# A change to a kernel

A Trainium2 kernel in Tile for eight cores. Each change is traced through the code before it is run; then its result is given, and at the end why.

## The inputs

From the reference program:

~~~python
kernel_name = 'mk_vit_tower_cls_d1_tok_img768_r4_ffe6b0'
~~~

The reference program's inputs, by name, type and shape, before any split over the cores:

~~~text
x: bfloat16 [8, 3, 128, 128]
cls_tok: bfloat16 [1, 1, 192]
L0_tok_W: bfloat16 [768, 192]
L0_tok_b: bfloat16 [192]
L0_tok_positions: bfloat16 [1, 192, 14, 14]
L0_tok_cls_embedding: bfloat16 [1, 1, 192]
L0_attn_Wqr: bfloat16 [192, 192]
L0_attn_Wqi: bfloat16 [192, 192]
L0_attn_Wkr: bfloat16 [192, 192]
L0_attn_Wki: bfloat16 [192, 192]
L0_attn_Wv: bfloat16 [192, 192]
L0_ffn_attn_q: bfloat16 [4, 192, 768]
L0_ffn_attn_k: bfloat16 [4, 192, 768]
L0_ffn_attn_v: bfloat16 [4, 192, 768]
L0_ffn_attn_o: bfloat16 [4, 768, 192]
L0_ffn_ffn_wi: bfloat16 [4, 192, 768]
L0_ffn_ffn_wo: bfloat16 [4, 768, 192]
L0_ffn_ln1: bfloat16 [4, 192]
L0_ffn_ln2: bfloat16 [4, 192]
L0_ffn_ln_f: bfloat16 [192]
L0_ffn_rel_emb: bfloat16 [32, 12]
L0_ffn_gate_w: bfloat16 [2, 192, 8]
L0_ffn_moe_w1: bfloat16 [2, 8, 192, 768]
L0_ffn_moe_w2: bfloat16 [2, 8, 768, 192]
~~~

## The kernel

This version passes the check below.

~~~python
import ml_dtypes
import numpy as np
import concourse.bass as bass
from concourse import mybir
BF = mybir.dt.bfloat16
F32 = mybir.dt.float32
AF = mybir.ActivationFunctionType
OP = mybir.AluOpType
AX = mybir.AxisListType
ET = mybir.EngineType
N = 66
D = 192
H = 12
L = 4
E = 8
FF = 768
NEG_BUCKETS = [0, 1, 2, 3, 4, 5, 6, 7, 8, 8, 8, 8, 9, 9, 9, 9, 10, 10, 10, 10, 10, 10, 10] + [11] * 9 + [12] * 14 + [13] * 18 + [14] * 2
POS_BUCKETS = [0] + [b + 16 for b in NEG_BUCKETS[1:]]
def input_shard_spec():
    return {"x": (("core_a", "core_b", "hbm"), None, None, None)}
def _consts():
    oh = np.zeros((32, 262), np.float32)
    for i in range(131):
        d = i - 65
        b = POS_BUCKETS[d] if d >= 0 else NEG_BUCKETS[-d]
        oh[b, i] = 1.0
        oh[b, 131 + 130 - i] = 1.0
    c = np.zeros((128, 268), np.float32)
    c[:, 0:128] = np.eye(128)
    for j in range(N):
        c[j, 128 + N - 1 - j] = 1.0
    c[0, 194] = 1.0
    c[1, 195] = 1.0
    c[2, 196 : 194 + N] = 1.0
    c[0:N, 260:268] = np.arange(8)
    return c.astype(ml_dtypes.bfloat16), oh.astype(ml_dtypes.bfloat16)
def kernel(tc, ins, outs):
    nc = tc.nc
    out = outs[0]
    cst_np, oh_np = _consts()
    cst_d = nc.inline_tensor(cst_np, name="cst")
    oh_d = nc.inline_tensor(oh_np, name="oh")
    idf_d = nc.inline_tensor(np.eye(96, 128, dtype=np.float32), name="idf")
    scr = nc.dram_tensor("bias_scr", [12, 262], BF)
    with (
        tc.tile_pool(name="w", bufs=1) as wp,
        tc.tile_pool(name="lw", bufs=3) as lwp,
        tc.tile_pool(name="mw", bufs=8) as mwp,
        tc.tile_pool(name="sb", bufs=2) as sp,
        tc.tile_pool(name="ph", bufs=1, space=bass.MemoryType.PSUM) as php,
        tc.tile_pool(name="pa", bufs=7, space=bass.MemoryType.PSUM) as pap,
    ):
        with tc.manual_schedule(engines={ET.PE, ET.Activation, ET.DVE, ET.Pool, ET.SP}):
            mine = _body(tc, nc, ins, scr, cst_d, oh_d, idf_d, wp, lwp, mwp, sp, php, pap)
        every = mwp.tile([33, 8, 2 * D], BF, name="every", tag="w1")
        with tc.collective(replica_groups=[list(range(8))], shared_outs=[every[:]], sems=1) as cc:
            (recv,) = cc.sems
            inc = cc.remote_dma_broadcast_einops(every[:], mine[:], remote_sem=recv, repeat="R p f -> S p R f")
            cc.wait_inc(recv, inc, acquire=[every[:]])
        nc.sync.dma_start(out=out[:, :, :].rearrange("r (p s) f -> p r (s f)", s=2), in_=every[:])
def _body(tc, nc, ins, scr, cst_d, oh_d, idf_d, wp, lwp, mwp, sp, php, pap):
    V, S, G, T = nc.vector, nc.scalar, nc.gpsimd, nc.tensor
    def ps(shape, dt=F32):
        return pap.tile(shape, dt, name="pa", tag="pa")
    def wt(shape, name, dt=BF):
        return wp.tile(shape, dt, name=name)
    def st(shape, name, dt=F32):
        return sp.tile(shape, dt, name=name, tag=name)
    def mm(o, lhsT, rhs, start=False, stop=True):
        T.matmul(o, lhsT, rhs, start=start, stop=stop, skip_group_check=True)
    x2 = lwp.tile([96, 2, FF], BF, name="x2", tag="wv")[:].rearrange("p a b -> p (a b)")
    xin = ins["x"]
    def load_x(r, c, eng):
        eng.dma_start(
            out=x2[r * 48 + c * 16 : r * 48 + (c + 1) * 16, 8 - 8 * r : 1032 - 8 * r].rearrange("p (a w) -> p a w", a=8),
            in_=xin[0, c, :, :].rearrange("(a i) w -> i a w", i=16),
        )
    wtok_t = wt([96, 8 * D + 32], "wtok")
    wtok = wtok_t[:, 0 : 8 * D].rearrange("p (j d) -> p j d", d=D)
    wtv = ins["L0_tok_W"][:, :].rearrange("(p r j) d -> r p (j d)", j=8, r=2)
    cst = wt([128, 268], "cst_sb")
    posf = wt([96, 2, 14, 14], "posf")
    rows = wt([3, D], "rows")
    relb = wt([32, H], "relb")
    oh = wt([32, 262], "oh_sb")
    lnr = wt([9, D], "lnr")
    idf = wt([96, 128], "idf_sb", F32)
    aw = {nm: wt([96, 2, D], "aw" + nm) for nm in ("Wqr", "Wqi", "Wkr", "Wki", "Wv")}
    def load_aw(nm, eng):
        pat = "(c p) d -> p c d" if nm == "Wv" else "(p c) d -> p c d"
        eng.dma_start(out=aw[nm][:], in_=ins["L0_attn_" + nm][:, :].rearrange(pat, p=96))
    nc.sync.dma_start(out=wtok_t[:, 0 : 8 * D], in_=wtv)
    load_x(0, 2, G)
    load_x(1, 2, G)
    for c in range(2):
        load_x(0, c, nc.scalar)
        load_x(1, c, nc.sync)
    nc.sync.dma_start(out=posf[:], in_=ins["L0_tok_positions"][0].rearrange("(c p) a b -> p c a b", p=96))
    nc.scalar.dma_start(out=cst[:], in_=cst_d[:])
    G.dma_start(out=rows[0:1, :], in_=ins["cls_tok"][0, :, :])
    G.dma_start(out=rows[1:2, :], in_=ins["L0_tok_cls_embedding"][0, :, :])
    G.dma_start(out=rows[2:3, :], in_=ins["L0_tok_b"][:].unsqueeze(0))
    load_aw("Wkr", nc.sync)
    load_aw("Wki", nc.sync)
    load_aw("Wqr", nc.sync)
    load_aw("Wqi", nc.sync)
    load_aw("Wv", nc.sync)
    S.preload_act_table_set("natural_log_exp_and_others")
    G.dma_start(out=relb[:], in_=ins["L0_ffn_rel_emb"][:, :])
    G.dma_start(out=oh[:], in_=oh_d[:])
    G.dma_start(out=lnr[0:4, :], in_=ins["L0_ffn_ln1"][:, :])
    G.dma_start(out=lnr[4:8, :], in_=ins["L0_ffn_ln2"][:, :])
    G.dma_start(out=lnr[8:9, :], in_=ins["L0_ffn_ln_f"][:].unsqueeze(0))
    gw = {}
    def late_loads():
        G.dma_start(out=idf[:], in_=idf_d[:])
        for m in range(2):
            gw[2 * m + 1] = wt([96, 2, E], f"gw{m}")
            G.dma_start(out=gw[2 * m + 1][:], in_=ins["L0_ffn_gate_w"][m].rearrange("(c p) e -> p c e", p=96))
    wq, wk, wv, wo, wi, wf = [], [], [], [], [], []
    w1, w2 = {}, {}
    biasR = wt([N, H, N], "biasR")
    biasT = wt([N, H, N], "biasT")
    tb = wt([12, 262], "tb")
    def padded(pool, name, tag, n):
        t = pool.tile([128, n + 32], BF, name=name, tag=tag)
        G.memset(t[:, n : n + 32], 0.0)
        return t
    def load_layer(l):
        for lst, nm, key in ((wq, "wq", "attn_q"), (wk, "wk", "attn_k"), (wv, "wv", "attn_v")):
            t = lwp.tile([96, 2, FF], BF, name=f"{nm}{l}", tag=nm)
            nc.sync.dma_start(out=t[:], in_=ins["L0_ffn_" + key][l].rearrange("(c p) f -> p c f", p=96))
            lst.append(t)
        t = padded(lwp, f"wo{l}", "wo", 6 * D)
        nc.sync.dma_start(out=t[:, 0 : 6 * D].rearrange("p (t d) -> p t d", d=D), in_=ins["L0_ffn_attn_o"][l].rearrange("(t p) d -> p t d", p=128))
        wo.append(t)
        if l == 0:
            nc.sync.dma_start(out=scr[:, :], in_=tb[:])
        t = lwp.tile([96, 2, FF], BF, name=f"wi{l}", tag="wi")
        nc.sync.dma_start(out=t[:], in_=ins["L0_ffn_ffn_wi"][l].rearrange("(c p) f -> p c f", p=96))
        wi.append(t)
        t = padded(lwp, f"wf{l}", "wf", 6 * D)
        nc.sync.dma_start(out=t[:, 0 : 6 * D].rearrange("p (t x) -> p t x", t=3), in_=ins["L0_ffn_ffn_wo"][l].rearrange("(t p s) d -> p t (s d)", p=128, s=2))
        wf.append(t)
        if l == 0:
            scr_t = scr[:, :].tensor
            nc.sync.dma_start(out=biasR[:], in_=bass.AP(scr_t, 0, [[1, N], [262, H], [1, N]]))
            nc.sync.dma_start(out=biasT[:], in_=bass.AP(scr_t, 131, [[1, N], [262, H], [1, N]]))
    def load_moe(l):
        m = l // 2
        w1[l], w2[l] = [], []
        for e in range(0, E, 2):
            a = mwp.tile([96, 2, 2, FF], BF, name=f"w1_{m}_{e}", tag="w1")
            b = padded(mwp, f"w2_{m}_{e}", "w2", 12 * D)
            nc.sync.dma_start(out=a[:], in_=ins["L0_ffn_moe_w1"][m, e : e + 2].rearrange("e (c p) f -> p e c f", p=96))
            nc.sync.dma_start(out=b[:, 0 : 12 * D].rearrange("p (e t x) -> p e t x", e=2, t=3), in_=ins["L0_ffn_moe_w2"][m, e : e + 2].rearrange("e (t p s) d -> p e t (s d)", p=128, s=2))
            w1[l] += [a[:, 0], a[:, 1]]
            w2[l] += [b[:, 0 : 6 * D + 32], b[:, 6 * D : 12 * D + 32]]
    ident = cst[:, 0:128]
    i66 = cst[0:N, 0:N]
    i96 = cst[0:96, 0:96]
    anti = cst[0:N, 128 : 128 + N]
    sel = cst[0:3, 194 : 194 + N]
    ones_t = wt([128, 512], "ones")
    V.memset(ones_t[:], 1.0)
    ones = ones_t[0:96, 0:128]
    def bank():
        return ps([128, 512])
    def warm(n, t=None):
        t = t or bank()
        for _ in range(n):
            T.matmul(t[:], ones_t[:, 0:128], ones_t[:], start=True, stop=True)
    epst = {}
    for e_ in (1e-5, 1e-6, 1e-11):
        t = wt([128, 1], f"eps{len(epst)}", F32)
        V.memset(t[:], e_)
        epst[e_] = t
    kt0 = wt([128, 3, N], "kt0")
    vm = wt([N, 2, 672], "vm")
    V.memset(vm[:], 0.0)
    V.memset(wtok_t[:, 8 * D :], 0.0)
    ob = wt([N, 672], "ob")
    kbd = [wt([128, 6, 2, N], f"kbd{i}") for i in range(2)]
    vbd = [wt([N, 6, 4, 64], f"vbd{i}") for i in range(2)]
    e01 = wt([N, 2, 128], "e01")
    def late_consts():
        G.memset(ob[:], 0.0)
        G.memset(ob[:].rearrange("p (i w) -> p i w", w=112)[:, :, 0:16], 1.0)
        for i in range(2):
            G.memset(kbd[i][:], 0.0)
            G.memset(vbd[i][:, :, 1:3, :], 0.0)
        G.memset(e01[:], 0.0)
        G.memset(e01[:, 0, 0:64], 1.0)
        G.memset(e01[:, 1, 64:128], 1.0)
    posc = wt([96, 2, 14, 8], "posc")
    pcv = posc[:].rearrange("p c a (b g) -> p (c a) b g", g=4)
    pfv = posf[:].rearrange("p c a (b g) -> p (c a) b g", g=7)
    V.tensor_copy(out=pcv[:, :, :, 0:1], in_=pfv[:, :, :, 0:1])
    V.tensor_copy(out=pcv[:, :, :, 1:4], in_=pfv[:, :, :, 1:6:2])
    def headw(name):
        t = wt([96, 2, H, 32], name)
        return t, t[:].rearrange("p c (t i) w -> p c i t w", i=4)
    wQ1, wQ1v = headw("wQ1")
    wQ2, wQ2v = headw("wQ2")
    wK1, wK1v = headw("wK1")
    wVT = wt([96, 2, D], "wVT")
    def transp(nm):
        tp = ps([96, 2, D], BF)
        for c in range(2):
            for o in range(2):
                dst = tp[:, c, o * 96 : (o + 1) * 96]
                if nm != "Wv":
                    dst = tp[:, c].rearrange("p (h o d) -> p o h d", o=2, d=8)[:, o]
                T.transpose(dst, aw[nm][:, o, c * 96 : (c + 1) * 96], i96)
        return tp, tp[:].rearrange("p c (i t d) -> p c i t d", i=4, d=16)
    hT0_t = php.tile([128, 2, N], F32, name="hT", tag="hT")
    hT0 = hT0_t[0:96]
    warm(8)
    for j in range(8):
        for c in range(2):
            mm(hT0_t[:, c, 2:N], wtok_t[:, j * D + c * 96 : j * D + c * 96 + 128], x2[:, 8 + j : 8 + j + 1009 : 16], start=(j == 0 and c == 0))
    for c in range(2):
        pc = posc[:, c].rearrange("p (b a) g -> p b a g", a=7)
        ho = hT0[:, c, 2:N].rearrange("p (b a g) -> p b a g", a=4, g=8)
        mm(ho[:, :, 0, :], i96, pc[:, :, 0, :])
        mm(ho[:, :, 1:4, :], i96, pc[:, :, 1:6:2, :])
    for c in range(2):
        mm(hT0[:, c, :], rows[:, c * 96 : (c + 1) * 96], sel)
    def chain(ssum, parts, eps, scale, nm, cols=N):
        lg = st([parts, cols], "lg" + nm)
        S.activation(lg[:], ssum, AF.Ln, bias=epst[eps][0:parts, :], scale=scale)
        rs = st([parts, cols], "rs" + nm)
        S.activation(rs[:], lg[:], AF.Exp, scale=-0.5)
        return rs
    def mean_sub(hb, raw, dt, nm):
        ms = ps([128, N])
        for c in range(2):
            mm(ms[:], ones, hb[:, c, :], start=(c == 0))
        hc = st([96, 2, N], "hc" + nm, dt)
        V.scalar_tensor_tensor(hc[:], ms[0:96, :].unsqueeze(1).to_broadcast([96, 2, N]), -1.0 / D, raw[:], op0=OP.mult, op1=OP.add)
        return hc
    def sumsq(sq):
        ss = ps([128, N])
        for c in range(2):
            mm(ss[:], ones, sq[:, c, :], start=(c == 0))
        return ss
    sqp = wt([96, 2, 128], "sqp")
    V.memset(sqp[:], 0.0)
    def sums(sq_, with_col):
        ss = ps([128, N + 1])
        for c in range(2):
            mm(ss[:, 0:N], ones, sq_[:, c, 0:N], start=(c == 0))
        if with_col:
            for c in range(2):
                mm(ss[:, N : N + 1], sq_[:, c, :], ones[:, 0:1])
        return ss
    raw0 = sp.tile([96, 2, N], F32, name="raw0", tag="raw0", bufs=1)
    hb = st([96, 2, N], "hb", BF)
    V.tensor_copy(out=hb[:], in_=hT0)
    S.copy(raw0[:], hT0)
    def put(eng, dst, lo, src, neg=False):
        for c in range(2):
            o_, i_ = dst[:, c, :, :, lo : lo + 16], src[:, c]
            if neg:
                S.mul(o_, i_, -1.0)
            elif eng is S:
                S.copy(o_, i_)
            else:
                eng.tensor_copy(out=o_, in_=i_)
    _, tkr = transp("Wkr")
    put(V, wK1v, 0, tkr)
    _, tki = transp("Wki")
    put(S, wK1v, 16, tki)
    hcb = mean_sub(hb, raw0, BF, "a")
    wb = bank()
    S.activation(sqp[:, :, 0:N], hcb[:], AF.Square)
    _, tqr = transp("Wqr")
    put(V, wQ1v, 0, tqr)
    _, tqi = transp("Wqi")
    warm(2, wb)
    ss = sums(sqp, True)
    put(V, wQ1v, 16, tqi)
    rs1 = chain(ss[:], 128, 1e-5, 1.0 / D, "m", N + 1)
    rs, rsc = rs1[:, 0:N], rs1[0:N, N : N + 1]
    put(S, wQ2v, 16, tqr, neg=True)
    G.tensor_copy(out=wQ2[:, :, :, 0:16], in_=wQ1[:, :, :, 16:32])
    def proj(w, t, c):
        return w[:, c].rearrange("p h d -> p (h d)")[:, t * 128 : (t + 1) * 128]
    k1p = ps([128, 3, N])
    for t in range(3):
        for c in range(2):
            mm(k1p[:, t, :], proj(wK1, t, c), hcb[:, c, :], start=(t == 0 and c == 0))
    V.tensor_tensor(kt0[:], k1p[:], rs.unsqueeze(1).to_broadcast([128, 3, N]), op=OP.mult)
    q12 = wt([128, 6, N], "q12")
    for i, w in enumerate((wQ1, wQ2)):
        qp_ = ps([128, 3, N])
        if i == 1:
            warm(3, wb)
        for t in range(3):
            for c in range(2):
                mm(qp_[:, t, :], proj(w, t, c), hcb[:, c, :], start=(t == 0 and c == 0))
        S.copy(q12[:, 3 * i : 3 * i + 3, :], qp_[:])
    tb_ps = ps([12, 262])
    T.matmul(tb_ps[:], relb[:], oh[:], start=True, stop=True)
    S.copy(tb[:], tb_ps[:])
    load_layer(0)
    load_layer(1)
    load_moe(1)
    load_layer(2)
    late_loads()
    late_consts()
    tp, _ = transp("Wv")
    V.tensor_copy(out=wVT[:], in_=tp[:])
    lnw_f = wt([96, 2, 9], "lnw_f", F32)
    zt = []
    for g in range(2):
        pr = [ps([N, 2, 3, N]) for _ in range(2)]
        for o in range(2):
            for t in range(3):
                for i_ in range(2):
                    r = slice((2 * g + i_) * 32, (2 * g + i_) * 32 + 32)
                    mm(pr[i_][:, o, t, :], q12[r, 3 * o + t, :], kt0[r, t, :], start=(o == 0 and t == 0))
        z = st([N, 2, 3, N], "s2")
        for i_ in range(2):
            s1 = st([N, 2, 3, N], "s1")
            S.activation(s1[:], pr[i_][:], AF.Square, scale=rsc)
            V.scalar_tensor_tensor(z[:, i_], s1[:, 0], 1.6e-17, s1[:, 1], op0=OP.max, op1=OP.add)
        zt.append(z[:].rearrange("p i t q -> p (i t) q"))
        if g == 0:
            v0p = ps([N, D])
            for c in range(2):
                mm(v0p[:], hcb[:, c, :], wVT[:, c, :], start=(c == 0))
            for c in range(2):
                V.tensor_scalar_mul(
                    vm[:, c, :].rearrange("p (i w) -> p i w", w=112)[:, :, 0:16],
                    v0p[:, c * 96 : (c + 1) * 96].rearrange("p (i d) -> p i d", d=16),
                    rsc,
                )
    lzs, mxl, sds = [], [], []
    for g in range(2):
        lz = st([N, 6, N], "s1")
        S.activation(lz[:], zt[g], AF.Ln, scale=0.0625)
        ml = st([N, 6], "ml")
        V.tensor_reduce(ml[:], lz[:], axis=AX.X, op=OP.max)
        lzs.append(lz)
        mxl.append(ml)
    for g in range(2):
        S.activation(zt[g], lzs[g][:], AF.Exp, scale=0.5)
        mx = st([N, 6], "mx")
        S.activation(mx[:], mxl[g][:], AF.Exp, scale=0.5)
        sd = st([N, 6, N], "sd", BF)
        V.tensor_tensor(sd[:], zt[g], mx[:].unsqueeze(2).to_broadcast([N, 6, N]), op=OP.subtract)
        sds.append(sd)
    wb = bank()
    warm(13, wb)
    lnp = ps([96, 2, 10], BF)
    for c in range(2):
        T.transpose(lnp[:, c, 0:9], lnr[:, c * 96 : (c + 1) * 96], ident[0:9, 0:9])
    V.tensor_copy(out=lnw_f[:], in_=lnp[:, :, 0:9])
    iota8 = wt([N, 8], "iota8", F32)
    V.tensor_copy(out=iota8[:], in_=cst[0:N, 260:268])
    h1 = wt([96, 2, N], "h1", F32)
    hb = st([96, 2, N], "hb", BF)
    tqs = []
    for g in range(2):
        tq = ps([N, 6, N], BF)
        for j in range(6):
            T.transpose(tq[:, j, :], sds[g][:, j, :], i66)
        tqs.append(tq)
        warm(1, wb)
    pts = []
    for g in range(2):
        pt = st([N, 6, N], "pt", BF)
        S.activation(pt[:], tqs[g][:], AF.Exp)
        pts.append(pt)
    cns = []
    for g in range(2):
        pt = pts[g]
        sm = ps([128, N])
        for j in range(6):
            mm(sm[:], ob[:, j * 96 : j * 96 + 128], pt[:, j, :], start=(j == 0))
        cx = ps([128, N])
        for j in range(6):
            mm(cx[:], vm[:, g, j * 96 : j * 96 + 128], pt[:, j, :], start=(j == 0))
        lg = st([96, N], "lg0")
        S.activation(lg[:], sm[0:96, :], AF.Ln)
        rc = st([96, N], "rc0")
        S.activation(rc[:], lg[:], AF.Exp, scale=-1.0)
        cn = st([96, N], "cn0")
        V.tensor_tensor(cn[:], cx[0:96, :], rc[:], op=OP.mult)
        cns.append(cn)
    for g in range(2):
        V.tensor_tensor(hb[:, g, :], cns[g][:], raw0[:, g, :], op=OP.add)
        G.tensor_tensor(h1[:, g, :], cns[g][:], raw0[:, g, :], op=OP.add)
    warm(3, wb)
    hc = mean_sub(hb, h1, F32, "b")
    hT_t = php.tile([128, 2, N], F32, name="hT", tag="hT")
    hT = hT_t[0:96]
    hres = wt([96, 2, N], "hres", F32)
    h1T = wt([33, 2, D], "h1T", F32)
    def lnb(col):
        return lnw_f[:, :, col : col + 1].to_broadcast([96, 2, N])
    def bc(rs, n, parts=128):
        return rs[0:parts, :].unsqueeze(1).to_broadcast([parts, n, N])
    def up(w, nx, t, pst, n_, start):
        for c in range(2):
            mm(pst[:, n_, :], w[:, c, t * 128 : (t + 1) * 128], nx[:, c, :], start=(start and c == 0))
    def upf(w, nx, t, pst, n_, start):
        o = (t // 2) * 256 + t % 2
        for c in range(2):
            mm(pst[:, n_, :], w[:, c, o : o + 255 : 2], nx[:, c, :], start=(start and c == 0))
    def down(w, act, t, n_):
        for c in range(2):
            mm(hT_t[:, c, :], w[:, t * D + c * 96 : t * D + c * 96 + 128], act[:, n_, :])
    def downf(w, act, t, n_):
        for c in range(2):
            o = t * D + c * 96
            mm(hT_t[:, c, :], w[:, o : o + 128], act[:, n_, :])
    for l in range(L):
        src = hc[:] if l == 0 else hT
        kb, vb = kbd[l % 2], vbd[l % 2]
        sq = st([96, 2, N], "sq", BF)
        S.activation(sq[:], src, AF.Square)
        hw = st([96, 2, N], "hw", BF)
        V.tensor_tensor(hw[:], src, lnb(l), op=OP.mult)
        qp0, kp0 = ps([128, 3, N]), ps([128, 3, N])
        sb0 = ps([128, 7, N])
        ss = sb0[:, 6, :]
        sps = [sb0[0:N, 0:6, :], ps([N, 6, N])[:]]
        stp = [ps([N, 6, N]) for _ in range(2)]
        qp1 = ps([128, 3, N])
        for g in range(2):
            mm(sps[g], anti, biasR[:, g * 6 : (g + 1) * 6, :], start=True)
        if l == 0:
            warm(2, wb)
        for c in range(2):
            mm(ss, ones, sq[:, c, :])
        for t in range(3):
            up(wq[l], hw, t, qp0, t, t == 0)
        for t in range(3):
            up(wk[l], hw, t, kp0, t, t == 0)
        for t in range(3):
            up(wq[l], hw, 3 + t, qp1, t, t == 0)
        if l == 0:
            rs = chain(ss, 128, 1e-11, (1.0 + 1e-6) / D, "")
            rln = chain(ss[0:96, :], 96, 1e-5, 1.0 / D, "n")
        else:
            rs = chain(ss, 128, 1e-6, 1.0 / D, "")
        nx = st([96, 2, N], "nx", BF)
        G.tensor_tensor(nx[:], hw[:], bc(rs, 2, 96), op=OP.mult)
        if l == 0:
            G.tensor_tensor(hres[:], hc[:], bc(rln, 2, 96), op=OP.mult)
        q = st([128, 6, N], "q", BF)
        V.tensor_tensor(q[:, 0:3, :], qp0[:], bc(rs, 3), op=OP.mult)
        for hh in range(2):
            hs = slice(hh * 64, (hh + 1) * 64)
            V.tensor_tensor(kb[hs, 0:3, hh, :], kp0[hs], rs[hs, :].unsqueeze(1).to_broadcast([64, 3, N]), op=OP.mult)
        V.tensor_tensor(q[:, 3:6, :], qp1[:], bc(rs, 3), op=OP.mult)
        for g in range(2):
            mm(stp[g][:], anti, biasT[:, g * 6 : (g + 1) * 6, :], start=True)
        kp1 = ps([128, 3, N])
        for t in range(3):
            up(wk[l], nx, 3 + t, kp1, t, t == 0)
        for hh in range(2):
            hs = slice(hh * 64, (hh + 1) * 64)
            S.copy(kb[hs, 3:6, hh, :], kp1[hs])
        def scores(g):
            for j in range(3):
                t = 3 * g + j
                mm(sps[g][:, 2 * j : 2 * j + 2, :], q[:, t, :], kb[:, t])
            for j in range(6):
                h = g * 6 + j
                mm(stp[g][:, j, :], kb[:, h // 2, h % 2, :], q[:, h // 2, :])
            ng = st([N, 6], "ng", BF)
            V.tensor_reduce(ng[:], sps[g], axis=AX.X, op=OP.max, negate=True)
            return ng
        def vproj(f, vp, c):
            mm(vp[:], nx[:, c, :], wv[l][:, c, f * 384 : (f + 1) * 384], start=(c == 0))
        def vevac(f, vp, cp):
            cp(vb[:, f * 3 : (f + 1) * 3, 0:4:3, :], vp[:])
        def probs(g, ng):
            for j in range(6):
                mm(stp[g][:, j, :], ng[:, j : j + 1].to_broadcast([N, N]), i66)
            pt = st([N, 6, N], "pt", BF)
            S.activation(pt[:], stp[g][:], AF.Exp)
            return pt
        ngs = [scores(0), scores(1)]
        vp0 = ps([N, 3, 2, 64])
        vproj(0, vp0, 0)
        pts = [probs(0, ngs[0])]
        vproj(0, vp0, 1)
        pts.append(probs(1, ngs[1]))
        vevac(0, vp0, V.tensor_copy)
        vp1 = ps([N, 3, 2, 64])
        vproj(1, vp1, 0)
        vproj(1, vp1, 1)
        vevac(1, vp1, V.tensor_copy)
        if l == 0:
            T.matmul(hT_t[:], idf[:], hres[:], start=True, stop=True, skip_group_check=True)
        lgs = []
        for g in range(2):
            sm = ps([128, 3, N])
            ptv = pts[g][:].rearrange("p (t a) q -> p t a q", a=2)
            for a in range(2):
                mm(sm[:], e01[:, a, :], ptv[:, :, a, :], start=(a == 0))
            lg = sp.tile([128, 3, N], F32, name="lg2", tag="s1")
            S.activation(lg[:], sm[:], AF.Ln)
            lgs.append(lg)
        css, cxs = [], []
        for g in range(2):
            cx = ps([128, 3, N])
            for j in range(6):
                h = g * 6 + j
                a = h % 2
                mm(cx[:, j // 2, :], vb[:, h // 2, 2 * a : 2 * a + 2, :].rearrange("p a d -> p (a d)"), pts[g][:, j, :], start=(j == 0))
            cxs.append(cx)
        for g in range(2):
            rc = sp.tile([128, 3, N], F32, name="rc2", tag="s2")
            S.activation(rc[:], lgs[g][:], AF.Exp, scale=-1.0)
            cs = st([128, 3, N], "cs", BF)
            V.tensor_tensor(cs[:], cxs[g][:], rc[:], op=OP.mult)
            css.append(cs)
        if l == 2:
            hp_ = ps([33, 2, D])
            for s_ in range(2):
                for c in range(2):
                    T.matmul(hp_[:, s_, c * 96 : (c + 1) * 96], h1[:, c, s_ : N : 2], idf[:, 0:96], start=(s_ == 0 and c == 0), stop=True, skip_group_check=True)
            S.copy(h1T[:], hp_[:])
        wb = bank()
        for g in range(2):
            if g == 0 and l != 2:
                warm(3, wb)
            for j in range(3):
                down(wo[l], css[g], g * 3 + j, j)
        moe = l in (1, 3)
        sq = sqp if moe else st([96, 2, N], "sq", BF)
        S.activation(sq[:, :, 0:N], hT, AF.Square)
        ha = st([128, 6, N], "ha", BF)
        hw = st([96, 2, N], "hw", BF)
        V.tensor_tensor(hw[:], hT, lnb(4 + l), op=OP.mult)
        if not moe:
            ss = ps([128, N])
            hps = [ps([128, 3, N]) for _ in range(2)]
            warm(1, wb)
            for c in range(2):
                mm(ss[:], ones, sq[:, c, :], start=(c == 0))
            for t in range(3):
                upf(wi[l], hw, t, hps[0], t, t == 0)
            rs = chain(ss[:], 128, 1e-6, 1.0 / D, "")
            for t in range(3):
                upf(wi[l], hw, 3 + t, hps[1], t, t == 0)
            for g in range(2):
                V.scalar_tensor_tensor(ha[:, 3 * g : 3 * g + 3, :], hps[g][:, 0:3, :], 0.0, bc(rs, 3), op0=OP.max, op1=OP.mult)
            warm(2, wb)
            for t in range(6):
                downf(wf[l], ha, t, t)
            if l == 0:
                load_layer(3)
                load_moe(3)
            continue
        warm(2, wb)
        ss = sums(sqp, True)
        hps = [ps([128, 3, N]) for _ in range(2)]
        gp = ps([N, E])
        for c in range(2):
            mm(gp[:], hw[:, c, :], gw[l][:, c, :], start=(c == 0))
        for g in range(2):
            for t in range(3):
                upf(wi[l], hw, 3 * g + t, hps[g], t, t == 0)
        rs1 = chain(ss[:], 128, 1e-6, 1.0 / D, "m", N + 1)
        rs, rsc = rs1[:, 0:N], rs1[0:N, N : N + 1]
        nx = st([96, 2, N], "nx", BF)
        t8 = st([N, 8], "t8")
        V.max(t8[:], gp[:])
        dl = st([N, 1], "dl")
        V.tensor_tensor(dl[:], t8[:, 1:2], t8[:, 0:1], op=OP.subtract)
        ix = st([N, 8], "ix", mybir.dt.uint32)
        V.max_index(ix[:], t8[:], gp[:])
        V.tensor_tensor(nx[:], hw[:], bc(rs, 2, 96), op=OP.mult)
        ex = st([N, 1], "ex")
        S.activation(ex[:], dl[:], AF.Exp, scale=rsc)
        S.preload_act_table_set("gelu_and_others")
        ixf = st([N, 2], "ixf")
        G.tensor_copy(out=ixf[:], in_=ix[:, 0:2])
        m0 = st([N, E], "m0")
        G.tensor_scalar(m0[:], iota8[:], ixf[:, 0:1], None, op0=OP.is_equal)
        m1 = st([N, E], "m1")
        G.tensor_scalar(m1[:], iota8[:], ixf[:, 1:2], None, op0=OP.is_equal)
        cwb = sp.tile([128, E, N], BF, name="cwb", tag="cwb", bufs=1)
        cw = st([N, E], "cw", BF)
        ges = {}
        def gelu(e, src):
            ge = sp.tile([128, 6, N], BF, name="ge", tag="ge", bufs=5)
            S.activation(ge[:], src[:], AF.Gelu)
            ges[e] = ge
        def w1mm(e, raw=None):
            hp = ps([128, 6, N])
            for t in range(6):
                upf(w1[l][e], nx if raw is None else raw, t, hp, t, t == 0)
            if raw is None:
                gelu(e, hp)
            return hp
        def w2e(e):
            gg = sp.tile([128, 6, N], BF, name="gg", tag="gg", bufs=3)
            V.tensor_tensor(gg[:], ges[e][:], cwb[:, e, :].unsqueeze(1).to_broadcast([128, 6, N]), op=OP.mult)
            for t in range(6):
                downf(w2[l][e], gg, t, t)
        def relu_scaled(g):
            V.scalar_tensor_tensor(ha[:, 3 * g : 3 * g + 3, :], hps[g][:], 0.0, bc(rs, 3), op0=OP.max, op1=OP.mult)
        def cwmm(f):
            cp = ps([128, 4, N])
            for e in range(4):
                mm(cp[:, e, :], cw[:, f * 4 + e : f * 4 + e + 1].to_broadcast([N, 128]), i66, start=(e == 0))
            return cp
        hp0 = w1mm(0, hw)
        w1mm(1)
        relu_scaled(0)
        den = st([N, 1], "den")
        V.tensor_scalar_add(den[:], ex[:], 1.0)
        relu_scaled(1)
        rcp = st([N, 1], "rcp")
        V.reciprocal(rcp[:], den[:])
        cwu = st([N, E], "cwu")
        V.scalar_tensor_tensor(cwu[:], m1[:], ex[:], m0[:], op0=OP.mult, op1=OP.add)
        V.tensor_scalar_mul(cw[:], cwu[:], rcp[:])
        zs = sp.tile([128, 6, N], F32, name="zs", tag="s1")
        V.tensor_tensor(zs[:], hp0[:], bc(rs, 6), op=OP.mult)
        w1mm(2)
        gelu(0, zs)
        for t in range(6):
            downf(wf[l], ha, t, t)
        V.tensor_copy(out=cwb[:, 0:4, :], in_=cwmm(0)[:])
        w1mm(3)
        cp1 = cwmm(1)
        w1mm(4)
        nxt = 5
        for i_, e in enumerate((1, 2, 0, 3, 4, 5, 6, 7)):
            w2e(e)
            if i_ == 1:
                V.tensor_copy(out=cwb[:, 4:8, :], in_=cp1[:])
            if i_ >= 1 and nxt < E:
                w1mm(nxt)
                nxt += 1
                if nxt == E:
                    S.preload_act_table_set("natural_log_exp_and_others")
    sq = st([96, 2, N], "sq", BF)
    S.activation(sq[:], hT, AF.Square)
    fo = sp.tile([96, 2, N], BF, name="fo", tag="fb")
    V.tensor_tensor(fo[:], hT, lnb(8), op=OP.mult)
    ss = ps([33, 2])
    for s_ in range(2):
        for c in range(2):
            mm(ss[:, s_ : s_ + 1], sq[:, c, s_ : N : 2], ones[:, 0:1], start=(s_ == 0 and c == 0))
    ot = ps([33, 2, D], BF)
    for s_ in range(2):
        for c in range(2):
            T.transpose(ot[:, s_, c * 96 : (c + 1) * 96], fo[:, c, s_ : N : 2], i96)
    rs = chain(ss[:], 33, 1e-6, 1.0 / D, "f", 2)
    mine = wt([33, 2 * D], "mine")
    for s_ in range(2):
        V.scalar_tensor_tensor(mine[:, s_ * D : (s_ + 1) * D], ot[:, s_, :], rs[:, s_ : s_ + 1], h1T[:, s_, :], op0=OP.mult, op1=OP.add)
    return mine
~~~

## The check

Each version is built for the chip and then run in the instruction-level simulator with its race detector on. The run must end, and the outputs must be finite and agree with the reference within bounds. A version can fail by a data race, a semaphore race, a deadlock, NaN or inf, wrong values, a read of memory that it has not written, or a refusal by the build. The simulator fills memory that was never written with NaN and refuses most reads of bytes that still belong to an earlier tile. Tile gives a tile its slot at its first write; tiles of one tag take their slots in the order in which the code first writes them, while other ready work may be reordered; a deadlock over slots is found when the kernel is built. The race detector takes semaphore waits and drains, with what follows from them, as order. Queue order serves between TensorE's matmuls and transposes, except in the row-tile case below; on another engine it does not order a compute instruction's write after an earlier compute instruction's read, whatever the distance. It also counts as data races, when nothing orders them, two engines on one PSUM bank and 32-partition quadrant, reads included; two matmuls from different row tiles of one tiling mode into one bank and quadrant; and two Pool instructions in which different Q7 cores both read or both write the same 16 partitions, the cores being counted from each operand's start partition. A wait on an engine's compute instruction covers its earlier compute instructions. Most reads of SBUF or PSUM bytes last written under another tensor's name are refused, padding included.

## Change 1, to the kernel above

~~~diff
--- before.py
+++ after.py
@@ -171,7 +171,7 @@
         for _ in range(n):
             T.matmul(t[:], ones_t[:, 0:128], ones_t[:], start=True, stop=True)
     epst = {}
-    for e_ in (1e-5, 1e-6, 1e-11):
+    for e_ in (1e-5, 1e-6, 1e-11, 1e-18):
         t = wt([128, 1], f"eps{len(epst)}", F32)
         V.memset(t[:], e_)
         epst[e_] = t
@@ -197,13 +197,14 @@
     pfv = posf[:].rearrange("p c a (b g) -> p (c a) b g", g=7)
     V.tensor_copy(out=pcv[:, :, :, 0:1], in_=pfv[:, :, :, 0:1])
     V.tensor_copy(out=pcv[:, :, :, 1:4], in_=pfv[:, :, :, 1:6:2])
-    def headw(name):
-        t = wt([96, 2, H, 32], name)
-        return t, t[:].rearrange("p c (t i) w -> p c i t w", i=4)
-    wQ1, wQ1v = headw("wQ1")
-    wQ2, wQ2v = headw("wQ2")
-    wK1, wK1v = headw("wK1")
-    wVT = wt([96, 2, D], "wVT")
+    blk0 = mwp.tile([96, 4, 2, 384], BF, name="blk0", tag="w1")
+    def headw(i):
+        t = blk0[:, i].rearrange("p c (h w) -> p c h w", w=32)
+        return t, t.rearrange("p c (t i) w -> p c i t w", i=4)
+    wQ1, wQ1v = headw(0)
+    wQ2, wQ2v = headw(1)
+    wK1, wK1v = headw(2)
+    wVT = blk0[:, 3, :, 0:D]
     def transp(nm):
         tp = ps([96, 2, D], BF)
         for c in range(2):
@@ -271,75 +272,90 @@
     put(V, wK1v, 0, tkr)
     _, tki = transp("Wki")
     put(S, wK1v, 16, tki)
-    hcb = mean_sub(hb, raw0, BF, "a")
+    ms = ps([128, N])
+    for c in range(2):
+        mm(ms[:], ones, hb[:, c, :], start=(c == 0))
+    msb = ms[0:96, :].unsqueeze(1).to_broadcast([96, 2, N])
+    hcb = st([96, 2, N], "hca", BF)
+    V.scalar_tensor_tensor(hcb[:], msb, -1.0 / D, raw0[:], op0=OP.mult, op1=OP.add)
     wb = bank()
     S.activation(sqp[:, :, 0:N], hcb[:], AF.Square)
     _, tqr = transp("Wqr")
     put(V, wQ1v, 0, tqr)
+    put(S, wQ2v, 16, tqr, neg=True)
     _, tqi = transp("Wqi")
     warm(2, wb)
     ss = sums(sqp, True)
     put(V, wQ1v, 16, tqi)
+    G.tensor_copy(out=wQ2[:, :, :, 0:16], in_=wQ1[:, :, :, 16:32])
+    raw0c = sp.tile([96, 2, N], F32, name="raw0c", tag="raw0c", bufs=1)
+    V.scalar_tensor_tensor(raw0c[:], msb, -1.0 / D, raw0[:], op0=OP.mult, op1=OP.add)
     rs1 = chain(ss[:], 128, 1e-5, 1.0 / D, "m", N + 1)
     rs, rsc = rs1[:, 0:N], rs1[0:N, N : N + 1]
-    put(S, wQ2v, 16, tqr, neg=True)
-    G.tensor_copy(out=wQ2[:, :, :, 0:16], in_=wQ1[:, :, :, 16:32])
     def proj(w, t, c):
         return w[:, c].rearrange("p h d -> p (h d)")[:, t * 128 : (t + 1) * 128]
-    k1p = ps([128, 3, N])
-    for t in range(3):
-        for c in range(2):
-            mm(k1p[:, t, :], proj(wK1, t, c), hcb[:, c, :], start=(t == 0 and c == 0))
-    V.tensor_tensor(kt0[:], k1p[:], rs.unsqueeze(1).to_broadcast([128, 3, N]), op=OP.mult)
-    q12 = wt([128, 6, N], "q12")
-    for i, w in enumerate((wQ1, wQ2)):
-        qp_ = ps([128, 3, N])
-        if i == 1:
-            warm(3, wb)
+    def project(w):
+        p_ = ps([128, 3, N])
         for t in range(3):
             for c in range(2):
-                mm(qp_[:, t, :], proj(w, t, c), hcb[:, c, :], start=(t == 0 and c == 0))
-        S.copy(q12[:, 3 * i : 3 * i + 3, :], qp_[:])
+                mm(p_[:, t, :], proj(w, t, c), hcb[:, c, :], start=(t == 0 and c == 0))
+        return p_
+    q12 = wt([128, 6, N], "q12")
+    k1p = project(wK1)
+    q1p = project(wQ1)
+    S.copy(q12[:, 0:3, :], q1p[:])
+    V.tensor_tensor(kt0[:], k1p[:], rs.unsqueeze(1).to_broadcast([128, 3, N]), op=OP.mult)
     tb_ps = ps([12, 262])
     T.matmul(tb_ps[:], relb[:], oh[:], start=True, stop=True)
-    S.copy(tb[:], tb_ps[:])
+    tp, _ = transp("Wv")
+    q2p = project(wQ2)
+    S.copy(q12[:, 3:6, :], q2p[:])
+    V.tensor_copy(out=wVT, in_=tp[:])
     load_layer(0)
     load_layer(1)
     load_moe(1)
     load_layer(2)
     late_loads()
     late_consts()
-    tp, _ = transp("Wv")
-    V.tensor_copy(out=wVT[:], in_=tp[:])
     lnw_f = wt([96, 2, 9], "lnw_f", F32)
-    zt = []
+    pr = [ps([N, 2, 3, N]) for _ in range(4)]
     for g in range(2):
-        pr = [ps([N, 2, 3, N]) for _ in range(2)]
         for o in range(2):
             for t in range(3):
-                for i_ in range(2):
-                    r = slice((2 * g + i_) * 32, (2 * g + i_) * 32 + 32)
+                for i_ in range(2 * g, 2 * g + 2):
+                    r = slice(i_ * 32, i_ * 32 + 32)
                     mm(pr[i_][:, o, t, :], q12[r, 3 * o + t, :], kt0[r, t, :], start=(o == 0 and t == 0))
-        z = st([N, 2, 3, N], "s2")
-        for i_ in range(2):
-            s1 = st([N, 2, 3, N], "s1")
-            S.activation(s1[:], pr[i_][:], AF.Square, scale=rsc)
-            V.scalar_tensor_tensor(z[:, i_], s1[:, 0], 1.6e-17, s1[:, 1], op0=OP.max, op1=OP.add)
-        zt.append(z[:].rearrange("p i t q -> p (i t) q"))
-        if g == 0:
-            v0p = ps([N, D])
-            for c in range(2):
-                mm(v0p[:], hcb[:, c, :], wVT[:, c, :], start=(c == 0))
-            for c in range(2):
-                V.tensor_scalar_mul(
-                    vm[:, c, :].rearrange("p (i w) -> p i w", w=112)[:, :, 0:16],
-                    v0p[:, c * 96 : (c + 1) * 96].rearrange("p (i d) -> p i d", d=16),
-                    rsc,
-                )
+    v0p = ps([N, D])
+    for c in range(2):
+        mm(v0p[:], hcb[:, c, :], wVT[:, c, :], start=(c == 0))
+    zs_ = [st([N, 2, 3, N], "s2") for _ in range(2)]
+    s1s = []
+    for i_ in range(3):
+        s1 = sp.tile([N, 2, 3, N], F32, name="s1", tag="s1", bufs=3)
+        S.activation(s1[:], pr[i_][:], AF.Square, scale=rsc)
+        s1s.append(s1)
+    s3 = sp.tile([N, 2, 3, N], F32, name="s3", tag="s3", bufs=1)
+    V.tensor_scalar_mul(s3[:], pr[3][:], rsc)
+    s1s.append(s3)
+    def zsum(i_, eng):
+        eng.tensor_tensor(zs_[i_ // 2][:, i_ % 2], s1s[i_][:, 0], s1s[i_][:, 1], op=OP.add)
+    zsum(0, G)
+    V.tensor_tensor(s3[:], s3[:], s3[:], op=OP.mult)
+    zsum(1, V)
+    zsum(3, V)
+    zsum(2, V)
+    zt = [z[:].rearrange("p i t q -> p (i t) q") for z in zs_]
+    for c in range(2):
+        V.tensor_scalar_mul(
+            vm[:, c, :].rearrange("p (i w) -> p i w", w=112)[:, :, 0:16],
+            v0p[:, c * 96 : (c + 1) * 96].rearrange("p (i d) -> p i d", d=16),
+            rsc,
+        )
+    S.copy(tb[:], tb_ps[:])
     lzs, mxl, sds = [], [], []
     for g in range(2):
-        lz = st([N, 6, N], "s1")
-        S.activation(lz[:], zt[g], AF.Ln, scale=0.0625)
+        lz = sp.tile([N, 6, N], F32, name="lz", tag="s1", bufs=3)
+        S.activation(lz[:], zt[g], AF.Ln, bias=epst[1e-18][0:N, :], scale=0.0625)
         ml = st([N, 6], "ml")
         V.tensor_reduce(ml[:], lz[:], axis=AX.X, op=OP.max)
         lzs.append(lz)
@@ -373,7 +389,8 @@
         pt = st([N, 6, N], "pt", BF)
         S.activation(pt[:], tqs[g][:], AF.Exp)
         pts.append(pt)
-    cns = []
+    cnb = st([96, 2, N], "hb", BF)
+    h1c = sp.tile([96, 2, N], F32, name="h1c", tag="h1c", bufs=1)
     for g in range(2):
         pt = pts[g]
         sm = ps([128, N])
@@ -386,14 +403,11 @@
         S.activation(lg[:], sm[0:96, :], AF.Ln)
         rc = st([96, N], "rc0")
         S.activation(rc[:], lg[:], AF.Exp, scale=-1.0)
-        cn = st([96, N], "cn0")
-        V.tensor_tensor(cn[:], cx[0:96, :], rc[:], op=OP.mult)
-        cns.append(cn)
-    for g in range(2):
-        V.tensor_tensor(hb[:, g, :], cns[g][:], raw0[:, g, :], op=OP.add)
-        G.tensor_tensor(h1[:, g, :], cns[g][:], raw0[:, g, :], op=OP.add)
+        V.tensor_tensor(cnb[:, g, :], cx[0:96, :], rc[:], op=OP.mult)
+        V.tensor_tensor(h1c[:, g, :], cnb[:, g, :], raw0c[:, g, :], op=OP.add)
+        G.tensor_tensor(h1[:, g, :], cnb[:, g, :], raw0[:, g, :], op=OP.add)
     warm(3, wb)
-    hc = mean_sub(hb, h1, F32, "b")
+    hc = mean_sub(cnb, h1c, F32, "b")
     hT_t = php.tile([128, 2, N], F32, name="hT", tag="hT")
     hT = hT_t[0:96]
     hres = wt([96, 2, N], "hres", F32)
@@ -503,7 +517,7 @@
             ptv = pts[g][:].rearrange("p (t a) q -> p t a q", a=2)
             for a in range(2):
                 mm(sm[:], e01[:, a, :], ptv[:, :, a, :], start=(a == 0))
-            lg = sp.tile([128, 3, N], F32, name="lg2", tag="s1")
+            lg = sp.tile([128, 3, N], F32, name="lg2", tag="s1", bufs=3)
             S.activation(lg[:], sm[:], AF.Ln)
             lgs.append(lg)
         css, cxs = [], []
@@ -529,7 +543,7 @@
         wb = bank()
         for g in range(2):
             if g == 0 and l != 2:
-                warm(3, wb)
+                warm(2 if l else 3, wb)
             for j in range(3):
                 down(wo[l], css[g], g * 3 + j, j)
         moe = l in (1, 3)
@@ -623,7 +637,7 @@
         cwu = st([N, E], "cwu")
         V.scalar_tensor_tensor(cwu[:], m1[:], ex[:], m0[:], op0=OP.mult, op1=OP.add)
         V.tensor_scalar_mul(cw[:], cwu[:], rcp[:])
-        zs = sp.tile([128, 6, N], F32, name="zs", tag="s1")
+        zs = sp.tile([128, 6, N], F32, name="zs", tag="s1", bufs=3)
         V.tensor_tensor(zs[:], hp0[:], bc(rs, 6), op=OP.mult)
         w1mm(2)
         gelu(0, zs)
~~~

### Trace

Step 1, the hunks in order.
- `epst` gains a fourth tile, `eps3`, filled with 1e-18.
- `wQ1`, `wQ2`, `wK1` and `wVT` become views of `blk0`, an `mwp` tile of tag `w1`.
- `mean_sub` is unrolled for the first norm. PSUM tile `ms` stays live until `raw0c`, a new SBUF tile. The negated put and the Pool copy move up.
- `project` replaces the projection loops. `q12` halves are copied separately. `warm(3, wb)` goes. The `Wv` transpose and the `wVT` copy move above the load calls.
- `S.copy(tb[:], tb_ps[:])` leaves its place before `load_layer(0)` and reappears after the `vm` writes.
- Four `pr` tiles are allocated together. `s1` gets three buffers, `s3` is new, and the max with 1.6e-17 becomes an add plus a bias of 1e-18 in `Ln`.
- `cnb` (tag `hb`) and `h1c` replace `cn` and the old `hb` sums.
- `lg2` and `zs` take `bufs=3`. One warm count falls from 3 to 2 for l of 1 and 3.

Step 2, `blk0` sizes and views. `blk0` is 4*2*384 = 3072 bf16 = 6144 bytes. `w1_{m}_{e}` is 2*2*768 = 3072 bf16, also 6144, and `every` is 8*384 = 3072. The slot size of tag `w1` is unchanged. `blk0[:, i]` has shape [96, 2, 384], and with w=32 gives h=12, then t=3 and i=4. `proj` takes columns t*128 to t*128+128, at most 384.

Are all the bytes read from `blk0` written? For `wK1`, the puts at 0 and 16 fill each 32-wide head. For `wQ1`, `tqr` and `tqi` do the same. For `wQ2`, the negated `tqr` fills 16:32 and `G.tensor_copy(out=wQ2[:, :, :, 0:16], in_=wQ1[:, :, :, 16:32])` fills the rest, after the `wQ1` put in code order. `wVT` is columns 0:192 of block 3, written whole by `V.tensor_copy(out=wVT, in_=tp[:])`. Columns 192:384 of block 3 are never read.

Step 3, slots of tag `w1`. First writes come in the order `blk0`, four tiles of `load_moe(1)`, four of `load_moe(3)`, then `every`: ten tiles for eight slots. The ninth, the last tile of `load_moe(3)`, needs `blk0` released. Its last reader is `mm(v0p[:], hcb[:, c, :], wVT[:, c, :], ...)`, long before layer 0 ends, where `load_moe(3)` is called. `every` needs the first layer 1 expert tile released, whose readers end in layer 1. No cycle arises.

Step 4, PSUM slots of tag `pa`, seven. At `ss` the tiles live are `ms`, `tqi`, `ss`: three, as `tqr` is finished by both puts and `wb` by `warm(2, wb)`. At `q2p`: `tb_ps`, `tp`, `q2p`. At `v0p`: `tb_ps` (its reader is now later), `pr[0]` to `pr[3]` and `v0p`, six in all. Each `pr` is 396 fp32 = 1584 bytes, within one 2 KiB bank. The count fits.

Step 5, `tb`. The tile is made by `tb = wt([12, 262], "tb")` and has one writer, `S.copy(tb[:], tb_ps[:])`. Who reads it? Within `load_layer`, with l equal to 0, the line is `nc.sync.dma_start(out=scr[:, :], in_=tb[:])`. The changed order is:
- `T.matmul(tb_ps[:], relb[:], oh[:], ...)`
- `load_layer(0)`, which issues the SP store from `tb`, and further on the loads of `biasR` and `biasT` from `scr`
- `load_layer(1)`, `load_moe(1)`, `load_layer(2)`
- the scores and the `vm` writes
- `S.copy(tb[:], tb_ps[:])`

Is the call deferred in some way? `load_layer` is a plain Python function, so its instructions are traced at the call. Dependencies follow traced accesses: the store comes first, with no earlier write of `tb` to wait for, and the later copy is at most a write after that read. Nothing makes the store wait for the copy.

Does anything else put data in those bytes? No memset or DMA writes `tb`, and `wp` gives each name its own buffer. The 12 rows of 262 columns are therefore never written when the store reads them. This is a read of memory never written, on every schedule that keeps code order on SP. In the code those bytes go on through `scr` to `biasR` and `biasT` and into the scores of layer 0.

Step 6, could the reordering of ready work save it? The body is under `manual_schedule` with SP and Activation among its engines. Even a free scheduler keeps the traced direction of the read and the later write, so the copy cannot move before the store.

Step 7, the remaining new operands. `zsum(0, G)` reads `s1s` and writes `zs_[0]`, all SBUF, so Pool is legal. `V.tensor_scalar_mul(s3[:], pr[3][:], rsc)` has one PSUM tensor input, and `rsc` is a [66, 1] SBUF scalar; the Trainium skill's PSUM page allows one PSUM tensor input to VectorE. The two `msb` operations also take one PSUM input each. The in-place square of `s3` covers the same bytes exactly, and a two-tensor operation has no 2-port mode.

Step 8, tag `s1` with three buffers. `s1` tiles 0, 1, 2 fill them. `lz` 0 and 1 take the slots freed by `zsum(0)` and `zsum(1)`, which precede in code. `zs_` keeps two `s2` slots, both read through `zt` until `sd`. That is in order.

Step 9, numbers. The `Ln` argument becomes 0.0625*z + 1e-18, positive even for z of 0; the old floor gave 0.0625*1.6e-17 = 1e-18. `raw0c` is `raw0` less its mean, so `h1c` differs from the sum by a value constant along D, and the second `mean_sub` removes only the mean of `cnb`: consistent. `h1` still uses uncentred `raw0`. The rounding of `cnb` to bf16 is small.

Step 10, space. Three tiles of 1536 bytes and one of 768 leave `wp`. About 1584 for the third `s1`, 1584 for `s3` and 528 each for `raw0c` and `h1c` arrive, with 4 for `eps3`, and `cn0` goes. The total falls.

Step 11, weighing. The one fault found is certain: the store of `tb` to `scr` is traced before `tb` has any writer. It is met before any output is formed, so the unwritten read should be reported before a NaN check on later results. A refusal by the builder for the tile having no slot at that read is the less likely form of the same fault. The forecast is a failure by a read of never-written memory.

Verdict before the run: it reads memory that it has not written, or goes out of bounds (chance of passing: 3 in 100).

### Result

The version read memory that it had not written, or went out of bounds.

~~~text
concourse.bass_interp.WorkerFailure: Worker process crashed during simulation: 1 (exit code 1), 2 (exit code 1), 3 (exit code 1), 4 (exit code 1), 5 (exit code 1), 6 (exit code 1), 7 (exit code 1), 8 (exit code 1)
Worker 1 raised RuntimeError: Attempt to read data for sbuf tensor tb_153 (id: 22) accessed memory that's uninitialized
(The other workers' errors are in this exception's `raised`, and on stderr.)
~~~

## Trying a fix

Step 5 found this fault: `tb_153` in worker 1's message is `tb`, read by the store to `scr` before any write. The repair puts its one writer back ahead of `load_layer(0)`, behind both `q12` copies and the `wVT` copy, so the projection order of the change stays.

~~~diff
--- before.py
+++ after.py
@@ -312,4 +312,5 @@
     S.copy(q12[:, 3:6, :], q2p[:])
     V.tensor_copy(out=wVT, in_=tp[:])
+    S.copy(tb[:], tb_ps[:])
     load_layer(0)
     load_layer(1)
@@ -352,5 +353,4 @@
             rsc,
         )
-    S.copy(tb[:], tb_ps[:])
     lzs, mxl, sds = [], [], []
     for g in range(2):
~~~

The store to `scr` now follows the write of `tb` and waits for it. `tb_ps` is released before the four `pr` tiles and `v0p`, so PSUM pressure falls to five live tiles there; no tile or byte is added. The remaining risk is a fault hidden by the first: `blk0` sharing tag `w1`, the three `s1` slots, or the numbers after `cnb` became bf16. Each recounts as sound. Chance of passing: 88 in 100.

The patched version passed the check.

The run confirms that `tb` is written before its store, and that no fault hidden behind it fails the check; it was not run on a chip. The patch cures the fault. It gives up the late place of the `tb` copy, which again stands ahead of the score squares on ScalarE. Right after `T.matmul(tb_ps[:], relb[:], oh[:], start=True, stop=True)` the code shows another place, not tried.

## Why change 1 failed

In straight code, Tile's access tracking gives a read no wait for a write traced after it; that comes from the code's order. Before the change, `S.copy(tb[:], tb_ps[:])` stood directly before `load_layer(0)`, which protected the store. On a chip (not run) the store would copy whatever SBUF held into `scr`, and the layer biases would be wrong, so a chip is harmed too.

The trace in hindsight. The forecast was right, and by the right cause. Steps 5 and 6 decided it and hold: the first found the read ahead of the only write, the second closed the escape by reordering. The sizes in step 10 hold: `wQ1`, `wQ2` and `wK1` are 2\*12\*32 bf16, so 1536 bytes each, and `wVT` is 2\*192 bf16, so 768. `lz` and `zs` fill the `s1` slot at its full 6\*66 fp32, 1584 bytes, and `lg2` is smaller. The sum falls: 5376 leaves plus 528 for two `cn0`, against 4228 arriving. The pass of the patched version bears out steps 3, 7, 8 and 9 as far as the check sees. For step 4 it has one PSUM tile fewer live at `v0p`, since `tb_ps` is read earlier; the failing version itself was built and reached the simulator, so its slots met no deadlock either.

To carry over. When a change moves a write of a tile later in the code, look at every read that it passes. Open each helper called in between and check that none of them, such as a load routine with a store under `if l == 0`, reads what that write leaves.
